# Transformer stack: gated attention, top-1 expert routing, cross-attention, factored feed-forward

A Trainium2 kernel in raw Bass, and a series of changes to it. Each change is traced through the code, then its result is given.

The kernel handles 2048 rows as 16 tiles of 128. `sweep_a` runs a lagged pipeline over these tiles with attention, a shared feed-forward and the routing; `sweep_b` runs 23 tiles of sorted rows through expert weights held in three `SLOT` buffers, picked by the entries of `TAB`. Meanwhile Pool and the PE expand a factored feed-forward into dense matrices, and four batches of cross-attention follow, with operands split into a high and a low part for the PE. Tensors reuse each other's space, and `f32r` allocates a twin tensor at the same offset for values stored in the PE's rounded format, which `rounded` reads back as F32. Each engine has its own instruction stream, and counted semaphores order them; Pool's later vector work counts itself on `pool`.

## The inputs

The reference program's inputs, by name, type and shape:

~~~text
x: float32 [4, 512, 256]
ctx_1024: float32 [4, 512, 256]
g_xattn: float32 [2]
g_ffn: float32 [2]
L0_xattn_Wq: float32 [256, 256]
L0_xattn_Wk: float32 [256, 256]
L0_xattn_Wv: float32 [256, 256]
L0_xattn_Wo: float32 [256, 256]
L0_ffn_w1s: float32 [256, 1024]
L0_ffn_w2s: float32 [256, 1024]
L0_ffn_w3s: float32 [1024, 256]
L0_ffn_W1: float32 [8, 256, 1024]
L0_ffn_W2: float32 [8, 256, 1024]
L0_ffn_W3: float32 [8, 1024, 256]
L0_ffn_Wg: float32 [256, 8]
L1_xattn_Wk: float32 [256, 256]
L1_xattn_Wv: float32 [256, 256]
L1_xattn_bv: float32 [256]
L1_xattn_Wq: float32 [256, 256]
L1_xattn_bq: float32 [256]
L1_xattn_Wo: float32 [256, 256]
L1_xattn_bo: float32 [256]
L1_ffn_W_exp: float32 [256, 1024]
L1_ffn_b_exp: float32 [1024]
L1_ffn_up_weights: float32 [10, 512, 2, 2]
L1_ffn_up_bias: float32 [1024]
L1_ffn_down_weights: float32 [10, 512, 2, 2]
L1_ffn_W_con: float32 [1024, 256]
L1_ffn_b_con: float32 [256]
L1_ffn_down_bias: float32 [256]
~~~

## The kernel

This version passes the check below. Parts that the changes do not touch are left out, as marked.

~~~python
from contextlib import ExitStack
import numpy as np
import concourse.bass as bass
from concourse import mybir
F32 = mybir.dt.float32
F32R = mybir.dt.float32r
I32 = mybir.dt.int32
U32 = mybir.dt.uint32
ALU = mybir.AluOpType
ACT = mybir.ActivationFunctionType
AX = mybir.AxisListType
P = 128
B, L, D = 4, 512, 256
T = B * L // P
TB = L // P
KD = D // P
NH = 16
DK = D // NH
F = 1024
KF = F // P
NE = 8
NT = T + NE - 1
SLOTS = 3
WS = 3 * KD * F
LOW, HIGH = 7, 3
EPS = 1e-5
def spread(v, axis, n):
    shape = list(v.shape)
    shape[axis] = n
    return v.broadcast_to(shape)
def build(nc, x, ctxT, gates, wq0, wkv0, wo0, wg, wexp, wk1, wv1, wq1, wo1, bv1, bq1, bo1,
          weT, be, upw, upb, dnw, wc, bc, db, out):
    with ExitStack() as ctx:
        start, twins = {}, {}
        def sb(name, shape, dt=F32):
            start[name] = (nc.sbuf_base + 31) // 32 * 32
            return ctx.enter_context(nc.sbuf_tensor(name, shape, dt))
        def f32r(v):
            t = v.tensor
            if t.name not in twins:
                twins[t.name] = nc.alloc_sbuf_tensor_at(t.name + "_r", list(t.shape), F32R, offset=start[t.name])
            return bass.AP(tensor=twins[t.name], offset=v.offset, ap=[list(a) for a in v.ap])
        def rounded(v):
            return f32r(v).bitcast(F32)
        def sem(name):
            return ctx.enter_context(nc.semaphore(name))
        xs = nc.dram_tensor("sorted_rows", (NT * P, D), F32).ap()
        ys = nc.dram_tensor("expert_rows", (NT * P, D), F32).ap()
        X = sb("X", [P, T, D])
        XN2 = sb("XN2", [P, T, D])
        SLOT = sb("SLOT", [P, SLOTS, WS])
# ... lines 52 to 54 left out
        WG = sb("WG", [P, KD, NE])
# ... lines 56 to 59 left out
        BIAS = sb("BIAS", [P, 4, D])
        BQ = sb("BQ", [P, KD])
        IDENT = sb("IDENT", [P, P])
        ABOVE = sb("ABOVE", [P, P])
        ONES = sb("ONES", [P, P])
        MHALF = sb("MHALF", [P, 1])
        GATE = sb("GATE", [P, 4])
        TG = sb("TG", [P, 4])
        IOTA8 = sb("IOTA8", [P, NE])
        IOTAM = sb("IOTAM", [P, T])
        IOTAT = sb("IOTAT", [1, NT])
        IOTAI = sb("IOTAI", [P, NE + T + NT], I32)
        PRODQ = sb("PRODQ", [P, DK * DK * NH])
        PRODV = sb("PRODV", [P, DK * DK * NH])
        SHARED = sb("SHARED", [P, 2 * F])
        CTX = SHARED[:, 0:2 * KD * P].rearrange("p (r k t) -> p r k t", r=2, k=KD)
        PR = SHARED[:, 2 * KD * P:2 * KD * P + 2 * D].rearrange("p (r d) -> p r d", r=2)
        KV = SHARED[:, 2 * KD * P + 2 * D:2 * F].rearrange("p (r d) -> p r d", r=2)
        XN = sb("XN", [P, D])
        XH = sb("XH", [P, D])
        XT = sb("XT", [P, KD, P])
        SC = sb("SC", [P, D])
        AO = sb("AO", [P, D])
        AT = sb("AT", [P, KD, P])
        X2T = sb("X2T", [P, KD, P])
        ST = sb("ST", [P, 2, 6])
        MV = sb("MV", [P, 2, 4])
        SM = sb("SM", [P, 2, DK])
        RI = sb("RI", [P, DK])
        LG = sb("LG", [P, NE])
        TOP = sb("TOP", [P, NE])
        TOPI = sb("TOPI", [P, NE], U32)
        TOPF = sb("TOPF", [P, 1])
        G = sb("G", [P, F])
        HA = sb("HA", [P, KF, P])
        OH = sb("OH", [P, T, NE])
        RANK = sb("RANK", [P, T, NE])
        LESS = sb("LESS", [P, NE, NE])
        CMP = sb("CMP", [P, NE * T])
        NTE = sb("NTE", [P, NE])
        BASE = sb("BASE", [P, NE])
        POSF = sb("POSF", [P, T])
        POS = sb("POS", [P, T], U32)
        EI = sb("EI", [1, NT])
        GE = sb("GE", [1, NT, NE])
        SUM2 = sb("SUM2", [1, SLOTS, NT])
        TAB = sb("TAB", [1, 1 + SLOTS, NT], I32)
        BASEI = sb("BASEI", [1, NE], I32)
        flatA = PRODQ[:, :]
        flatV = PRODV[:, :]
        XS = sb("XS", [P, 2, D])
        XST = sb("XST", [P, 2, KD, P])
        HB = SHARED[:, :].rearrange("p (r f) -> p r f", r=2)
        HBT = HA
        YS = sb("YS", [P, D])
        COEF = flatA.rearrange("p (r k c) -> p r k c", r=2, c=4)
        WEFF = flatA[:, 0:KD * F].rearrange("p (k f) -> p k f", k=KD)
        MDN = flatA[:, KD * F:2 * KD * F].rearrange("p (c d) -> p c d", c=KF)
        Z = flatV[:, 0:KF * D].rearrange("p (c d) -> p c d", c=KF)
        EB = flatV[:, KF * D:KF * D + 2 * F].rearrange("p (r f) -> p r f", r=2)
        W1P = D + 1
        x2 = XN2[:, :, :].rearrange("p t d -> p (t d)")
        RT = x2[:, 0:KF * W1P].rearrange("p (c d) -> p c d", c=KF)
        EC = x2[:, KF * W1P:KF * W1P + F]
        WET = sb("WET", [P, KF, W1P])
        CTXB = WET[:, :, :].rearrange("p c d -> p (c d)")[:, 0:KD * L].rearrange("p (k t) -> p k t", k=KD)
        HIC = sb("HIC", [P, 2, HIGH, 4, 4])
        UPB = sb("UPB", [P, KF])
        TMPH = sb("TMPH", [P, 4, W1P])
        TMP = TMPH[:, :, :].rearrange("p a b -> p (a b)")
        BH = sb("BH", [P, KF])
        sf = SLOT[:, :, :].rearrange("p s w -> p (s w)")
        at = [0]
        def part(n):
            at[0] += n
            return sf[:, at[0] - n:at[0]]
        XN3T = part(KD * L).rearrange("p (k t) -> p k t", k=KD)
        XN4T = part(KD * L).rearrange("p (k t) -> p k t", k=KD)
        QT = part(KD * L).rearrange("p (k t) -> p k t", k=KD)
        K1T = part(KD * L).rearrange("p (k t) -> p k t", k=KD)
        V1 = part(TB * D).rearrange("p (t d) -> p t d", t=TB)
        PS = part(2 * L).rearrange("p (r t) -> p r t", r=2)
        PT = part(L).rearrange("p (k t) -> p k t", k=TB)
        XNC = part(TB * D).rearrange("p (r d) -> p r d", r=TB)
        CC = part(D)
        CT = part(D).rearrange("p (k t) -> p k t", k=KD)
        H4 = part(KF * L).rearrange("p (c t) -> p c t", c=KF)
        TO = part(D)
        TY = part(D)
        YG = part(TB * D).rearrange("p (t d) -> p t d", t=TB)
        XN3TL, XN4TL, QTL, K1TL = [part(KD * L).rearrange("p (k t) -> p k t", k=KD) for _ in range(4)]
        PTL = part(L).rearrange("p (k t) -> p k t", k=TB)
        assert at[0] <= SLOTS * WS
        V1L = SHARED[:, 0:TB * D].rearrange("p (t d) -> p t d", t=TB)
        CTL = SHARED[:, TB * D:TB * D + D].rearrange("p (k t) -> p k t", k=KD)
        CTXL = WKV0[:, :, :].rearrange("p a b -> p (a b)").rearrange("p (k t) -> p k t", k=KD)
# ... lines 156 to 159 left out
        WEFFL = [G[:, :], HA[:, :, :].rearrange("p k t -> p (k t)")]
        MDNL = x2[:, 0:KF * D].rearrange("p (c d) -> p c d", c=KF)
        HF = [v.rearrange("p r d -> p (r d)") for v in (XS[:, :, :], XST[:, :, :, :].rearrange("p r k t -> p r (k t)"))]
        H4L = flatV.rearrange("p (c t) -> p c t", c=KF)
        NM = sb("NM", [P, 1])
        NMS = sb("NMS", [P, 2])
        SU = sb("SU", [P, 2])
        RC = sb("RC", [P, 1])
        STC = sb("STC", [P, TB, 6])
        MVC = sb("MVC", [P, TB, 2])
        VE = sb("VE", [P, TB])
        RS = sb("RS", [P, TB])
        BCD = sb("BCD", [P, D])
        PB = [ctx.enter_context(nc.psum_tensor(f"bank{i}", [P, 512], F32)) for i in range(8)]
# ... lines 174 to 197 left out
        e = {n: sem(n) for n in bnames}
        xs_in = [sem("xs_in0"), sem("xs_in1")]
        ys_out = sem("ys_out")
        pool = sem("pool")
        coef_in = [sem("coef_in0"), sem("coef_in1")]
        e_up = sem("e_up")
        rt_ps = sem("rt_ps")
        rt_sb = sem("rt_sb")
        rt_high = sem("rt_high")
        z_high = sem("z_high")
        wm_ps = sem("wm_ps")
        wm_high = sem("wm_high")
        wm_sb = sem("wm_sb")
        low_parts = sem("low_parts")
        ctx_split = sem("ctx_split")
        h4_high = sem("h4_high")
        h4_split = sem("h4_split")
        gathered = sem("gathered")
        x2_added = sem("x2_added")
# ... lines 217 to 226 left out
        LAG = 4
        PAUSE = 7
        def lag(j, par, n):
            m = par - n
            return j + m // 2, m % 2
        def sweep(eng, step, count, lags, start, ahead=0, pause=None, at_pause=None):
            def tiles(j, par, t):
                def of(n):
                    if t is not None and not 0 <= t - n < count:
                        return None
                    return lag(j, par, n)
# ... lines 238 to 249 left out
        def sweep_a(eng, step):
            sweep(eng, step, T, LAG, LAG // 2 + 1)
        def sweep_b(eng, step, at_pause=None):
            sweep(eng, step, NT, 2, 2, 2, PAUSE if at_pause else None, at_pause)
        def num(jp):
            return 2 * jp[0] + jp[1]
        def first(jp, n):
            return isinstance(jp[0], int) and num(jp) < n
        def ring_before(b, n):
            if isinstance(b, int) and b == 0:
                return n // 2
            return 9 * b - 6 + (n - 6 if isinstance(b, int) and b == B else n) // 2
        def norm_c(b):
            return 0 if isinstance(b, int) and b == 0 else 2 * b - 1
        def norm_d(b):
            return 2 * b - 1 if isinstance(b, int) and b == B else 2 * b
        def pair(v, r):
            return v[:, :, 2 * r * P:(2 * r + 2) * P].rearrange("p k (q t) -> p k q t", q=2)
        def flipped_bank(r):
            return PB[5 * r][:, :].rearrange("p (q k t) -> p k q t", q=2, k=KD)
        FOLD = [PB[n] for n in (6, 7, 1, 2)]
        def sweep_cd(eng, step):
            step(0, True, False, True)
            with eng.Fori(1, B - 1) as b:
                step(b, True, True, True)
            step(B - 1, True, True, False)
            step(B, False, True, False)
        @block.sync
        def _(sp):
            def load_tile(j, par):
                t = 2 * j + par
                if not (isinstance(j, int) and j == 0):
                    sp.wait_ge(tile_in[par], 32 * j)
                    sp.wait_ge(s["kv_done"], t - 1)
                sp.dma_start(X[:, t, :], x[bass.ds(t * P, P), :]).then_inc(tile_in[par], 16)
                sp.dma_start(CTX[:, par, :, :],
                             ctxT[:, bass.ds(t * P, P)].rearrange("(k p) t -> p k t", p=P))\
                    .then_inc(tile_in[par], 16)
            load_tile(0, 0)
            for w, src in ((WQ0, wq0), (WKV0, wkv0)):
                sp.dma_start(w[:, :, :], src.rearrange("(k p) n -> p k n", p=P)).then_inc(w_in, 16)
            load_tile(0, 1)
            for w, src in ((WO0, wo0), (WG, wg)):
                sp.dma_start(w[:, :, :], src.rearrange("(k p) n -> p k n", p=P)).then_inc(wg_in, 16)
            sp.dma_start(GATE[:, :], gates.partition_broadcast(P)).then_inc(wg_in, 16)
            sp.dma_start(SLOT[:, 2, :], wexp[NE]).then_inc(slot_in[2], 16)
            with sp.Fori(1, T // 2) as j:
                load_tile(j, 0)
                load_tile(j, 1)
            for w, src in ((WK1, wk1), (WV1, wv1), (WQ1, wq1), (WO1, wo1)):
                sp.dma_start(w[:, :, :], src.rearrange("(k p) n -> p k n", p=P)).then_inc(c_in, 16)
            for n, src in enumerate((bv1, bo1, bc, db)):
                sp.dma_start(BIAS[:, n, :], src.partition_broadcast(P)).then_inc(c_in, 16)
            with nc.allow_non_contiguous_dma("biases and coefficients by partition"):
                sp.dma_start(BQ[:, :], bq1.rearrange("(k p) -> p k", p=P)).then_inc(c_in, 16)
                sp.dma_start(UPB[:, :], upb.rearrange("(k p) -> p k", p=P)).then_inc(c_in, 16)
                for n, src in enumerate((upw, dnw)):
                    sp.dma_start(HIC[:, n, :, :, :], src[LOW:LOW + HIGH].rearrange(
                        "s (q p) c -> p s q c", p=P)).then_inc(c_in, 16)
                sp.dma_start(WET[:, :, 0:D], weT.rearrange("(c p) d -> p c d", p=P)).then_inc(c_in, 16)
                sp.dma_start(WET[:, :, D:W1P], be.rearrange("(c p o) -> p c o", p=P, o=1))\
                    .then_inc(c_in, 16)
            sp.dma_start(SLOT[:, 0, :], wexp[0]).then_inc(slot_in[0], 16)
            sp.dma_start(SLOT[:, 1, :], wexp[1]).then_inc(slot_in[1], 16)
            sp.wait_ge(s["y_done"], T)
            sp.dma_start(SLOT[:, 2, :], wexp[2]).then_inc(slot_in[2], 16)
            sp.wait_ge(tables, 1)
            for n in range(SLOTS, NE):
                base = sp.value_load(BASEI[0:1, n - 2:n - 1], min_val=1, max_val=NT + 1)
                sp.wait_ge(slot_uses, base)
                sp.dma_start(SLOT[:, n % SLOTS, :], wexp[n]).then_inc(slot_in[n % SLOTS], 16)
            sp.wait_ge(rt_ps, KF)
            def load_ctx(b):
                sp.dma_start(CTXB, ctxT[:, bass.ds(b * L, L)].rearrange("(k p) t -> p k t", p=P))\
                    .then_inc(ctx_in, 16)
            load_ctx(0)
            def outputs(b):
                for q in range(TB):
                    tile = b * TB + q
                    sp.wait_ge(c["fin_ready"], tile + 1)
                    sp.dma_start(out[bass.ds(tile * P, P), :], X[:, tile, :]).then_inc(stored, 16)
            def context_used(b):
                for n in (2, 3):
                    sp.wait_ge(ring_free[n % 2], ring_before(b, n) + 1)
# ... lines 334 to 343 left out
        def _(gp):
# ... lines 345 to 358 left out
            for r0 in range(0, NT, T):
                n = min(T, NT - r0)
                gp.dma_start(xs[r0 * P:(r0 + n) * P, :].rearrange("(t p) d -> p t d", p=P),
                             PRODV[:, 0:n * D].rearrange("p (t d) -> p t d", t=n)).then_inc(zeroed, 16)
            def step(of):
                if (t3 := of(3)) is not None:
                    gp.wait_ge(s["ln2_eps"], num(t3) + 1)
                    gp.tensor_tensor(MV[:, 1, 3:4], MV[:, 1, 2:3], MHALF[:, :], ALU.pow)\
                        .then_inc(s["ln2_rstd"], 1)
                if (t0 := of(0)) is not None:
                    gp.wait_ge(s["ln1_eps"], num(t0) + 1)
                    gp.tensor_tensor(MV[:, 0, 3:4], MV[:, 0, 2:3], MHALF[:, :], ALU.pow)\
                        .then_inc(s["ln1_rstd"], 1)
                if (t1 := of(1)) is not None:
                    n, par = num(t1), t1[1]
                    gp.wait_ge(s["exp_done"], n + 1)
                    gp.wait_ge(s["kv_sb"], n + 1)
                    if first(t1, 1):
                        gp.wait_ge(zeroed, 32)
                    for hf in range(2):
                        if not first(t1, 1):
                            gp.wait_ge(s["av_read"], 2 * (n - 1) + hf + 1)
                        H2 = NH // 2
                        o = PRODV[:, :].rearrange("p (f i h j) -> p f i h j", f=2, i=DK, h=H2)[:, hf]
                        pr = spread(PR[:, par, :].rearrange("p (i o j) -> p i o j", i=DK, o=1), 2, H2)
                        v = KV[:, par, D + hf * H2 * DK:D + (hf + 1) * H2 * DK]
                        v = spread(v.rearrange("p (o h j) -> p o h j", o=1, j=DK), 1, DK)
                        gp.tensor_tensor(o, pr, v, ALU.mult).then_inc(s["av_prod"], 1)
                        gp.wait_ge(s["av_prod"], 2 * n + hf + 1)
                        gp.tensor_tensor(o[:, :, :, 0:DK // 2], o[:, :, :, 0:DK // 2], o[:, :, :, DK // 2:DK],
                                         ALU.add).then_inc(s["av_half"], 1)
            sweep_a(gp, step)
            gp.wait_ge(zeroed, 32)
            gp.wait_ge(pos_ready, 1)
            gp.wait_ge(s["xn2_kept"], T)
# ... lines 394 to 396 left out
            done = [0]
            def run(ins):
                done[0] += 1
                ins.then_inc(pool, 1)
            def settle():
                gp.wait_ge(pool, done[0])
            stages = [(0, upw, k) for k in range(LOW)] + [(1, dnw, k) for k in reversed(range(LOW))]
            def load_coef(n):
# ... lines 405 to 412 left out
            load_coef(1)
            gp.dma_start(Z, wc.rearrange("(c p) d -> p c d", p=P)).then_inc(zeroed, 16)
            bufs = [EB[:, 0, :], EB[:, 1, :], EC]
            def low(n, src, dst):
                down, _, k = stages[n]
                w = 2 ** k
                a, b = (src.rearrange("p (n two w) -> p n two w", two=2, w=w)[:, :, i, :] for i in (0, 1))
                oa, ob = (dst.rearrange("p (n two w) -> p n two w", two=2, w=w)[:, :, i, :] for i in (0, 1))
                cf = [COEF[:, n % 2, :, i].rearrange("p (n w) -> p n w", w=w) for i in range(4)]
                if down:
                    cf[1], cf[2] = cf[2], cf[1]
                t = [TMP[:, i * F // 2:(i + 1) * F // 2].rearrange("p (n w) -> p n w", w=w) for i in range(2)]
                gp.wait_ge(coef_in[n % 2], 16 * (n // 2 + 1))
                settle()
                run(gp.tensor_tensor(oa, a, cf[0], ALU.mult))
                run(gp.tensor_tensor(t[0], b, cf[1], ALU.mult))
                run(gp.tensor_tensor(ob, a, cf[2], ALU.mult))
                run(gp.tensor_tensor(t[1], b, cf[3], ALU.mult))
                settle()
                if n + 2 < len(stages):
                    load_coef(n + 2)
                run(gp.tensor_tensor(oa, oa, t[0], ALU.add))
                run(gp.tensor_tensor(ob, ob, t[1], ALU.add))
            def eye(dst):
                settle()
                run(gp.memset(dst, 0.0))
                settle()
                v = dst.rearrange("p (c m) -> p c m", c=KF)
                run(gp.affine_select(out=v, in_=v, compare_op=ALU.not_equal, fill=1.0, base=0,
                                     pattern=[[0, KF], [-1, P]], channel_multiplier=1))
            def high(n, m, width, stage):
                bit = stage
                for q in range(4):
                    c0 = ((q >> bit) << (bit + 1)) | (q & ((1 << bit) - 1))
                    c1 = c0 | (1 << bit)
                    cf = [HIC[:, n, stage, q, i:i + 1] for i in range(4)]
                    if n:
                        cf[1], cf[2] = cf[2], cf[1]
                    settle()
                    for i, (src, k) in enumerate(((c0, 0), (c1, 1), (c0, 2), (c1, 3))):
                        run(gp.tensor_scalar(TMPH[:, i, 0:width], m[:, src, :], cf[k], None, ALU.mult))
                    settle()
                    run(gp.tensor_tensor(m[:, c0, :], TMPH[:, 0, 0:width], TMPH[:, 1, 0:width], ALU.add))
                    run(gp.tensor_tensor(m[:, c1, :], TMPH[:, 2, 0:width], TMPH[:, 3, 0:width], ALU.add))
            eye(bufs[0])
            for n in range(LOW):
                low(n, bufs[n % 2], bufs[1 - n % 2])
            settle()
            gp.nop().then_inc(e_up, 1)
            eye(bufs[0])
            order = [0, 2]
            for n in range(LOW):
                low(LOW + n, bufs[order[n % 2]], bufs[order[1 - n % 2]])
            gp.wait_ge(c_in, 16 * 14)
            gp.wait_ge(zeroed, 48)
            for st in reversed(range(HIGH)):
                high(1, Z, D, st)
            settle()
            gp.nop().then_inc(z_high, 1)
            gp.wait_ge(rt_sb, KF)
            for st in range(HIGH):
                high(0, RT, W1P, st)
            settle()
            run(gp.tensor_tensor(BH[:, :], RT[:, :, D], UPB[:, :], ALU.add))
            settle()
            gp.nop().then_inc(rt_high, 1)
            def split(full, lo):
                settle()
                run(gp.tensor_copy(f32r(lo), full))
                settle()
                run(gp.tensor_tensor(f32r(lo), full, rounded(lo), ALU.subtract))
                settle()
                run(gp.tensor_tensor(f32r(full), full, rounded(lo), ALU.subtract))
            def flat(v):
                return v.rearrange("p k t -> p (k t)")
            def split_ctx(b):
                gp.wait_ge(ctx_in, 16 * b + 16)
                split(flat(CTXB), flat(CTXL))
                settle()
                gp.nop().then_inc(ctx_split, 1)
            split_ctx(0)
            gp.wait_ge(ys_out, 16 * NT)
            def gather(b):
                if b:
                    gp.wait_ge(x2_added, TB * b)
                for q in range(TB):
                    t = TB * b + q
                    gp.indirect_dma_start(out=YG[:, q, :], out_offset=None, in_=ys,
                                          in_offset=bass.IndirectOffsetOnAxis(ap=POS[:, t:t + 1], axis=0))\
                        .then_inc(gathered, 16)
# ... lines 503 to 519 left out
        def _(pe):
            def product(dst, lhs, rhs, chunks, signal=None):
                for k in range(chunks):
                    last = pe.matmul(dst, lhs(k), rhs(k), start=(k == 0), stop=(k == chunks - 1))
                if signal is not None:
                    last.then_inc(signal, 1)
            def flip(bank, src, signal, n=KD):
                for k in range(n):
                    last = pe.transpose(bank[:, k * P:(k + 1) * P], src[:, k * P:(k + 1) * P], IDENT[:, :])
                last.then_inc(signal, 1)
# ... lines 530 to 534 left out
            def up_half(t3, hf):
                n = 2 * num(t3) + hf
                for bank, w, done, free in ((PB[6], W1, "h1_done", "gelu_done"),
# ... lines 538 to 540 left out
                    for q in range(4):
                        m = 4 * hf + q
                        product(bank[:, q * P:(q + 1) * P], lambda k: w[:, k, m * P:(m + 1) * P],
                                lambda k: X2T[:, k, :], KD, s[done] if q == 3 else None)
            def step(of):
                t0, t3, t4 = of(0), of(3), of(4)
                if t3 is not None:
# ... lines 548 to 604 left out
                last.then_inc(rank_ps, 1)
                for t in range(T):
                    last = pe.matmul(PB[4][:, 0:NE], ONES[:, :], OH[:, t, :], start=(t == 0), stop=(t == T - 1))
                last.then_inc(rank_ps, 1)
            sweep_a(pe, step)
            pe.wait_ge(tables, 1)
            pe.wait_ge(s["y_added"], T)
            def step_b(of):
                t0, t1, t2 = of(0), of(1), of(2)
                if t2 is not None:
                    n2 = num(t2)
                    for r, free in enumerate(("hT_a", "hT_d")):
                        pe.wait_ge(e["b_mult"], 2 * n2 + 1 + r)
                        if not first(t2, 1):
                            pe.wait_ge(e[free], n2)
                        flip(PB[5 + r], HB[:, t2[1], r * 512:(r + 1) * 512], e["hT_done"], 4)
                if t0 is not None:
                    n = num(t0)
                    pe.wait_ge(xs_in[t0[1]], 16 * t0[0] + 16)
                    if not first(t0, 1):
                        pe.wait_ge(e["sT_sb"], n)
                    flip(PB[0], XS[:, t0[1], :], e["sT_done"])
                if t1 is not None:
                    n = num(t1)
                    slot, *counts = [pe.value_load(TAB[0:1, r, bass.ds(n, 1)], min_val=lo, max_val=hi)
                                     for r, (lo, hi) in enumerate([(0, SLOTS - 1)] + SLOTS * [(16, 64)])]
                    for k in range(SLOTS):
                        pe.wait_ge(slot_in[k], counts[k])
                    pe.wait_ge(e["sT_sb"], n + 1)
                    for hf in range(2):
                        for bank, at, done, free in ((PB[1 + hf], 0, "b_h1", "b_gelu"),
                                                     (PB[3 + hf], KD * F, "b_h2", "b_mult")):
                            if not first(t1, 1):
                                pe.wait_ge(e[free], 2 * n + hf - 1)
                            product(bank[:, :], lambda k: XST[:, t1[1], k, :],
                                    lambda k: SLOT[:, bass.ds(slot, 1), at + k * F + hf * 512:
                                                   at + k * F + hf * 512 + 512].rearrange("p o f -> p (o f)"),
                                    KD, e[done])
                if t2 is not None:
                    slot = pe.value_load(TAB[0:1, 0, bass.ds(n2, 1)], min_val=0, max_val=SLOTS - 1)
                    pe.wait_ge(e["hT_a"], n2 + 1)
                    pe.wait_ge(e["hT_d"], n2 + 1)
                    if not first(t2, 1):
                        pe.wait_ge(e["by_sb"], n2)
                    product(PB[7][:, 0:D], lambda k: HBT[:, k, :],
                            lambda k: SLOT[:, bass.ds(slot, 1), 2 * KD * F + k * D:
                                           2 * KD * F + (k + 1) * D].rearrange("p o f -> p (o f)"),
                            KF, slot_uses)
            def fold_up():
                pe.wait_ge(e_up, 1)
                pe.wait_ge(c_in, 16 * 14)
                pe.wait_ge(e["sT_sb"], 2 * PAUSE)
                pe.wait_ge(e["by_sb"], 2 * PAUSE - 2)
                for m in range(KF):
                    if m >= 2:
                        pe.wait_ge(rt_sb, m - 1)
                    product(PB[0 if m % 2 == 0 else 7][:, 0:W1P], lambda k: EB[:, 1, m * P:(m + 1) * P],
                            lambda k: WET[:, m, :], 1, rt_ps)
                pe.wait_ge(rt_sb, KF)
# ... lines 664 to 677 left out
            def flipped(g):
                pe.wait_ge(c["c_xT_sb"], 2 * g + 2)
# ... lines 680 to 691 left out
            def values(r):
                def make(bank, full):
                    for h in range(2):
                        q = 2 * r + h
# ... lines 696 to 711 left out
            def keys_values(b):
                pe.wait_ge(ctx_split, b + 1)
                for m in range(KD):
                    fill(b, m, wide(WK1, WK1L, m, CTXB, CTXL))
# ... lines 716 to 787 left out
            def fold_down():
# ... lines 789 to 803 left out
                pe.wait_ge(wm_sb, 2 * KF)
            pe.wait_ge(c_in, 16 * 14)
            fold_down()
            pe.wait_ge(low_parts, 3 * 4 * KD)
            keys_values(0)
            for r in range(2):
# ... lines 810 to 815 left out
            def step(of):
                t0, t1, t3, t4 = of(0), of(1), of(3), of(4)
                def gelu(hf):
                    n = 2 * num(t4) + hf
                    act.wait_ge(s["h1_done"], n + 1)
                    if not first(t4, 1):
                        act.wait_ge(s["mult_done"], n - 1)
                    act.activation(G[:, hf * 512:(hf + 1) * 512], PB[6][:, :], ACT.Gelu)\
                        .then_inc(s["gelu_done"], 1)
                if t4 is not None:
                    gelu(0)
                if t3 is not None:
                    act.wait_ge(s["aT_done"], num(t3) + 1)
                    act.activation(AT[:, :, :].rearrange("p k t -> p (k t)"), PB[3][:, 0:D], ACT.Copy)\
                        .then_inc(s["aT_sb"], 1)
                if t4 is not None:
                    gelu(1)
                if t0 is not None:
                    n = num(t0)
                    act.wait_ge(s["kv_done"], n + 1)
                    if not first(t0, 2):
                        act.wait_ge(s["qk_prod"], n - 1)
                        act.wait_ge(s["av_prod"], 2 * n - 2)
                    act.activation(KV[:, t0[1], :], PB[4][:, :], ACT.Copy).then_inc(s["kv_sb"], 1)
                if t1 is not None:
                    n1 = num(t1)
                    act.wait_ge(s["shifted"], n1 + 1)
                    if not first(t1, 2):
                        act.wait_ge(s["av_prod"], 2 * n1 - 2)
                        act.wait_ge(s["sums"], n1 - 1)
                    act.activation(PR[:, t1[1], :], SC[:, :], ACT.Exp, scale=float(DK) ** -0.5)\
                        .then_inc(s["exp_done"], 1)
                if t3 is not None:
                    act.wait_ge(s["x2T_done"], num(t3) + 1)
                    act.activation(X2T[:, :, :].rearrange("p k t -> p (k t)"), PB[3][:, 0:D], ACT.Copy)\
                        .then_inc(s["x2T_sb"], 1)
                if t0 is not None:
                    act.wait_ge(s["xT_done"], num(t0) + 1)
                    act.activation(XT[:, :, :].rearrange("p k t -> p (k t)"), PB[0][:, 0:D], ACT.Copy)\
                        .then_inc(s["xT_sb"], 1)
                if t3 is not None:
                    act.activation(XN2[:, num(t3), :], XH[:, :], ACT.Copy).then_inc(s["xn2_kept"], 1)
            sweep_a(act, step)
            def load_rows(jp):
                act.dma_start(XS[:, jp[1], :], xs[bass.ds(num(jp) * P, P), :]).then_inc(xs_in[jp[1]], 16)
# ... lines 861 to 863 left out
            def step_b(of):
                t0, t1, t2 = of(0), of(1), of(2)
                if t2 is not None:
                    n2 = num(t2)
                    act.wait_ge(e["hT_done"], 2 * n2 + 1)
                    act.activation(HBT[:, 0:4, :].rearrange("p k t -> p (k t)"), PB[5][:, :], ACT.Copy)\
                        .then_inc(e["hT_a"], 1)
                if t0 is not None:
                    n = num(t0)
                    act.wait_ge(e["sT_done"], n + 1)
                    act.activation(XST[:, t0[1], :, :].rearrange("p k t -> p (k t)"), PB[0][:, 0:D], ACT.Copy)\
                        .then_inc(e["sT_sb"], 1)
                    if not isinstance(n, int) or n + 2 < NT:
                        load_rows((t0[0] + 1, t0[1]))
                if t1 is not None:
                    n = num(t1)
                    for hf in range(2):
                        act.wait_ge(e["b_h1"], 2 * n + hf + 1)
                        if not first(t1, 1):
                            act.wait_ge(e["b_mult"], 2 * n + hf - 1)
                        act.activation(G[:, hf * 512:(hf + 1) * 512], PB[1 + hf][:, :], ACT.Gelu)\
                            .then_inc(e["b_gelu"], 1)
                if t2 is not None:
                    act.wait_ge(slot_uses, n2 + 2)
                    if not first(t2, 1):
                        act.wait_ge(ys_out, 16 * n2)
                    act.activation(YS[:, :], PB[7][:, 0:D], ACT.Copy).then_inc(e["by_sb"], 1)
                    act.wait_ge(e["by_sb"], n2 + 1)
                    act.dma_start(ys[bass.ds(n2 * P, P), :], YS[:, :]).then_inc(ys_out, 16)
            def fold_up():
                act.wait_ge(scattered, 16 * T)
                for m in range(KF):
                    act.wait_ge(rt_ps, m + 1)
                    act.activation(RT[:, m, :], PB[0 if m % 2 == 0 else 7][:, 0:W1P], ACT.Copy)\
                        .then_inc(rt_sb, 1)
# ... lines 899 to 903 left out
            def copies(g, r, dst):
                act.wait_ge(c["c_xT"], TB * g + 2 * r + 2)
                act.activation(f32r(pair(dst, r)), flipped_bank(r), ACT.Copy).then_inc(c["c_xT_hi"], 1)
# ... lines 907 to 979 left out
        def _(dve):
# ... lines 981 to 984 left out
            def step(of):
                t0, t1, t2, t3, t4 = of(0), of(1), of(2), of(3), of(4)
                if t1 is not None:
# ... lines 988 to 991 left out
                    dve.tensor_tensor(
                        prod,
                        spread(PB[1][:, 0:D].rearrange("p (i o h) -> p i o h", i=DK, o=1), 2, DK),
                        spread(KV[:, par, 0:D].rearrange("p (o j h) -> p o j h", o=1, j=DK), 1, DK),
                        ALU.mult).then_inc(s["qk_prod"], 1)
                if t4 is not None:
                    if isinstance(t4[0], int) and num(t4) == T - 1:
# ... lines 999 to 1008 left out
                if t3 is not None:
# ... lines 1010 to 1013 left out
                    dve.scalar_tensor_tensor(X[:, n3, :], PB[5][:, 0:D], TG[:, 0:1], X[:, n3, :],
                                             ALU.mult, ALU.add).then_inc(s["x1_ready"], 1)
                if t0 is not None:
                    n0 = num(t0)
# ... lines 1018 to 1030 left out
                if t1 is not None:
                    dve.wait_ge(s["rowmax"], n + 1)
                    dve.tensor_tensor(SC[:, :].rearrange("p (i j) -> p i j", i=DK),
                                      SC[:, :].rearrange("p (i j) -> p i j", i=DK),
                                      spread(SM[:, 0, :].rearrange("p (i o) -> p i o", o=1), 2, DK),
                                      ALU.subtract).then_inc(s["shifted"], 1)
                for tt, r, nm in ((t3, 1, "ln2"), (t0, 0, "ln1")):
                    if tt is not None:
# ... lines 1039 to 1041 left out
                if t2 is not None:
                    n2 = num(t2)
                    dve.wait_ge(s["exp_done"], n2 + 1)
                    dve.tensor_reduce(SM[:, 1, :], PR[:, t2[1], :].rearrange("p (i j) -> p i j", i=DK),
                                      AX.X, ALU.add).then_inc(s["sums"], 1)
                if t3 is not None:
# ... lines 1048 to 1051 left out
                    dve.tensor_scalar(XH[:, :], X[:, n3, :], MV[:, 1, 0:1], MV[:, 1, 3:4],
                                      ALU.subtract, ALU.mult).then_inc(s["xn2_ready"], 1)
                if t0 is not None:
                    dve.wait_ge(s["ln1_rstd"], n0 + 1)
                    if not first(t0, 1):
                        dve.wait_ge(s["xT_done"], n0)
                    dve.tensor_scalar(XN[:, :], X[:, n0, :], MV[:, 0, 0:1], MV[:, 0, 3:4],
                                      ALU.subtract, ALU.mult).then_inc(s["xn_ready"], 1)
                if t2 is not None:
                    dve.wait_ge(s["sums"], n2 + 1)
                    dve.reciprocal(RI[:, :], SM[:, 1, :]).then_inc(s["recip"], 1)
                    if not first(t2, 1):
                        dve.wait_ge(s["aT_done"], n2)
                    aov = AO[:, :].rearrange("p (i h) -> p i h", i=DK)
                    for hf in range(2):
                        H2 = NH // 2
                        dve.wait_ge(s["av_half"], 2 * n2 + hf + 1)
                        dve.tensor_reduce(
                            aov[:, :, hf * H2:(hf + 1) * H2],
# ... lines 1071 to 1075 left out
                if t2 is not None:
                    dve.wait_ge(s["av_read"], 2 * n2 + 2)
                    dve.wait_ge(s["recip"], n2 + 1)
                    dve.tensor_tensor(aov, aov, spread(RI[:, :].rearrange("p (i o) -> p i o", o=1), 2, NH),
                                      ALU.mult).then_inc(s["a_ready"], 1)
                if t3 is not None:
                    hold(s["lg_sb"], n3 + 1)
                    dve.max(TOP[:, :], LG[:, :]).then_inc(s["top_ok"], 1)
                if t4 is not None:
                    n4 = num(t4)
                    dve.wait_ge(s["y_done"], n4 + 1)
                    dve.scalar_tensor_tensor(X[:, n4, :], PB[2][:, 0:D], TG[:, 2:3], X[:, n4, :],
                                             ALU.mult, ALU.add).then_inc(s["y_added"], 1)
                if t3 is not None:
                    if first(t3, 1):
# ... lines 1091 to 1096 left out
                    dve.tensor_scalar(OH[:, n3, :], IOTA8[:, :], TOPF[:, :], None, ALU.is_equal)\
                        .then_inc(s["oh_ok"], 1)
            def mult(t, hf):
                n = 2 * num(t) + hf
                dve.wait_ge(s["gelu_done"], n + 1)
# ... lines 1102 to 1111 left out
                def row(v, n, parts=P):
                    return spread(v.rearrange("p (o e) -> p o e", o=1), 1, n)
                def col(v, n):
                    return spread(v.rearrange("p (e o) -> p e o", o=1), 2, n)
                def grid(v, a):
                    return v.rearrange("p (a b) -> p a b", a=a)
# ... lines 1118 to 1143 left out
            sweep_a(dve, step)
            def step_b(of):
                t1, t2 = of(1), of(2)
                if t2 is not None:
                    n = num(t2)
                    dve.wait_ge(e["hT_done"], 2 * n + 2)
                    dve.tensor_copy(HBT[:, 4:8, :].rearrange("p k t -> p (k t)"), PB[6][:, :])\
                        .then_inc(e["hT_d"], 1)
                if t1 is not None:
                    n = num(t1)
                    for hf in range(2):
                        dve.wait_ge(e["b_gelu"], 2 * n + hf + 1)
                        dve.wait_ge(e["b_h2"], 2 * n + hf + 1)
                        if not first(t1, 2):
                            dve.wait_ge(e["hT_done"], 2 * n - 2)
                        dve.tensor_tensor(HB[:, t1[1], hf * 512:(hf + 1) * 512], PB[3 + hf][:, :],
                                          G[:, hf * 512:(hf + 1) * 512], ALU.mult).then_inc(e["b_mult"], 1)
            def split_weights():
                dve.wait_ge(c_in, 16 * 14)
                n = 0
                for w, los in ((WK1, WK1L), (WV1, WV1L), (WQ1, WQ1L), (WO1, WO1L)):
                    for k in range(KD):
                        full, lo = w[:, k, :], los[k]
                        dve.tensor_copy(f32r(lo), full).then_inc(low_parts, 1)
                        dve.wait_ge(low_parts, 3 * n + 1)
                        dve.tensor_tensor(f32r(lo), full, rounded(lo), ALU.subtract).then_inc(low_parts, 1)
                        dve.wait_ge(low_parts, 3 * n + 2)
                        dve.tensor_tensor(f32r(full), full, rounded(lo), ALU.subtract).then_inc(low_parts, 1)
                        n += 1
            sweep_b(dve, step_b, split_weights)
            dve.wait_ge(c_in, 16 * 14)
            dve.tensor_tensor(BCD[:, :], BIAS[:, 2, :], BIAS[:, 3, :], ALU.add).then_inc(bcd_ready, 1)
            def lower(lo, value, high, done):
                dve.tensor_tensor(f32r(lo), value, rounded(high), ALU.subtract).then_inc(done, 1)
            for n in range(KF):
                k, m0 = n // 4, 2 * (n % 4)
                dve.wait_ge(wm_high, n + 1)
                lower(WEFFL[k][:, m0 * P:(m0 + 2) * P], FOLD[n % 4][:, 0:2 * P],
                      WEFF[:, k, m0 * P:(m0 + 2) * P], wm_sb)
            for m in range(KF):
                dve.wait_ge(wm_high, KF + m + 1)
                lower(MDNL[:, m, :], FOLD[m % 4][:, 0:D], MDN[:, m, :], wm_sb)
            def lower_ring(b, n, lo, high):
                dve.wait_ge(ring_high[n % 2], 3 * b + n // 2 + 1)
                lower(lo, PB[6 + n % 2][:, :], high, ring_free[n % 2])
            def lower_keys(b):
                for m in range(KD):
                    lower_ring(b, m, K1TL[:, m, :], K1T[:, m, :])
# ... lines 1192 to 1196 left out
            def lower_queries(b):
                for m in range(KD):
                    dve.wait_ge(ring_high[m % 2], 3 * b + 3)
                    dve.scalar_tensor_tensor(f32r(QTL[:, m, :]), PB[6 + m % 2][:, :], BQ[:, m:m + 1],
                                             rounded(QT[:, m, :]), ALU.add, ALU.subtract).then_inc(ring_free[m % 2], 1)
            def lower_rows(g, dst, lo):
                for r in range(2):
                    dve.wait_ge(c["c_xT_hi"], 2 * g + r + 1)
# ... lines 1205 to 1219 left out
            def norm_rows(t0, g):
# ... lines 1221 to 1223 left out
                for q in range(TB):
                    dve.tensor_scalar(XNC[:, q, :], X[:, t0 + q, :], MVC[:, q, 0:1], RS[:, q:q + 1],
                                      ALU.subtract, ALU.mult).then_inc(c["c_xn"], 1)
            def finish(b, q):
                m = TB * b - TB + q
# ... lines 1229 to 1235 left out
            def next_rows(b):
                dve.wait_ge(gathered, 16 * TB * b + 16 * TB)
                for q in range(TB):
                    dve.scalar_tensor_tensor(X[:, TB * b + q, :], YG[:, q, :], TG[:, 2:3], X[:, TB * b + q, :],
                                             ALU.mult, ALU.add).then_inc(x2_added, 1)
                hold(x2_added, TB * b + TB)
                norm_stats(TB * b, norm_c(b))
# ... lines 1243 to 1318 left out
def kernel(x, ctx_1024, g_xattn, g_ffn, L0_xattn_Wq, L0_xattn_Wk, L0_xattn_Wv, L0_xattn_Wo,
# ... lines 1320 to 1325 left out
    def by_dim(w):
        return np.asarray(w).reshape(NH, DK, D).transpose(2, 1, 0).reshape(D, D)
    def chunks(w):
        w = np.asarray(w)
        return w.reshape(w.shape[0] // P, P, w.shape[1]).transpose(1, 0, 2).reshape(P, -1)
# ... lines 1331 to 1352 left out
    args = [nc.dram_tensor(k, v.shape, mybir.dt.from_np(v.dtype), kind="ExternalInput").ap()
            for k, v in arrays.items()]
    out = nc.dram_tensor("out", (B * L, D), F32, kind="ExternalOutput").ap()
# ... lines 1356 to 1359 left out
~~~

## The check

Each version is built for the chip and then run in the instruction-level simulator with its race detector on. The run must end, and the outputs must be finite and agree with the reference within bounds. A version can fail by a data race (a PSUM bank conflict among them), a semaphore race, a deadlock, NaN or inf, wrong values, a read of memory that it has not written, or a refusal by the build. The simulator fills memory that was never written with NaN and refuses most reads of bytes that still belong to an earlier tile.

## Change 1, to the kernel above

This one passes the check and is taken as given; a later change starts from it.

~~~diff
--- before.py
+++ after.py
@@ -611,8 +611,13 @@
             pe.wait_ge(s["y_added"], T)
             def step_b(of):
                 t0, t1, t2 = of(0), of(1), of(2)
+                if t1 is not None:
+                    n = num(t1)
+                    slot, *counts = [pe.value_load(TAB[0:1, r, bass.ds(n, 1)], min_val=lo, max_val=hi)
+                                     for r, (lo, hi) in enumerate([(0, SLOTS - 1)] + SLOTS * [(16, 64)])]
                 if t2 is not None:
                     n2 = num(t2)
+                    slot2 = pe.value_load(TAB[0:1, 0, bass.ds(n2, 1)], min_val=0, max_val=SLOTS - 1)
                     for r, free in enumerate(("hT_a", "hT_d")):
                         pe.wait_ge(e["b_mult"], 2 * n2 + 1 + r)
                         if not first(t2, 1):
~~~

## Change 2, to the kernel above

~~~diff
--- before.py
+++ after.py
@@ -1174,7 +1174,7 @@
             dve.wait_ge(c_in, 16 * 14)
             dve.tensor_tensor(BCD[:, :], BIAS[:, 2, :], BIAS[:, 3, :], ALU.add).then_inc(bcd_ready, 1)
             def lower(lo, value, high, done):
-                dve.tensor_tensor(f32r(lo), value, rounded(high), ALU.subtract).then_inc(done, 1)
+                dve.tensor_tensor(f32r(lo), value, high, ALU.subtract).then_inc(done, 1)
             for n in range(KF):
                 k, m0 = n // 4, 2 * (n % 4)
                 dve.wait_ge(wm_high, n + 1)
~~~

The DVE helper `lower` now subtracts `high` read directly, where it read `rounded(high)` before, for every caller. Two things are to be checked: whether the plain view of `high` returns the rounded bytes stored through its `f32r` twin, and whether the callers' waits, such as `wm_high` and `ring_high`, order that read after the store.

The first caller on the DVE is the loop `for n in range(KF)`, whose `high` is `WEFF[:, k, m0 * P:(m0 + 2) * P]`, a view of `PRODQ` through `flatA`. The kernel above, which passes the check, reads this operand as `rounded(high)`, that is through the twin `PRODQ_r`. For that read to be accepted, the bytes must belong to `PRODQ_r` by then. The bare `high` names `PRODQ` instead, at the same offset.

For n = 0, `dve.wait_ge(wm_high, n + 1)` needs one increment before the read, and `lower_ring` waits for `ring_high[n % 2]` to reach `3 * b + n // 2 + 1`. Neither wait is altered, so the order is what it was.

The read fails by ownership. The `WEFF` loop stands ahead of the `MDN` loop and of the calls through `lower_ring`, so its first pass, on columns 0 to 255 of `WEFF`, is met first. The simulator refuses a read through `PRODQ` of bytes that belong to `PRODQ_r`. On a chip both names give the same address and 4-byte words, and no harm would follow.

Verdict: it reads memory that it has not written, or goes out of bounds.

Result: the version read memory that it had not written, or went out of bounds.

~~~text
RuntimeError: Attempt to read data for sbuf tensor PRODQ (id: 29) accessed memory that's potentially conflicting with
  - PRODQ_r_4308 (line 41, 
~~~

## Change 3, on top of change 1

This one passes the check and is taken as given; later changes start from it.

~~~diff
--- before.py
+++ after.py
@@ -121,6 +121,7 @@
         x2 = XN2[:, :, :].rearrange("p t d -> p (t d)")
         RT = x2[:, 0:KF * W1P].rearrange("p (c d) -> p c d", c=KF)
         EC = x2[:, KF * W1P:KF * W1P + F]
+        TMPZ = x2[:, 0:4 * D].rearrange("p (a d) -> p a d", a=4)
         WET = sb("WET", [P, KF, W1P])
         CTXB = WET[:, :, :].rearrange("p c d -> p (c d)")[:, 0:KD * L].rearrange("p (k t) -> p k t", k=KD)
         HIC = sb("HIC", [P, 2, HIGH, 4, 4])
@@ -204,6 +205,7 @@
         rt_ps = sem("rt_ps")
         rt_sb = sem("rt_sb")
         rt_high = sem("rt_high")
+        z_first = sem("z_first")
         z_high = sem("z_high")
         wm_ps = sem("wm_ps")
         wm_high = sem("wm_high")
@@ -267,6 +269,12 @@
             return v[:, :, 2 * r * P:(2 * r + 2) * P].rearrange("p k (q t) -> p k q t", q=2)
         def flipped_bank(r):
             return PB[5 * r][:, :].rearrange("p (q k t) -> p k q t", q=2, k=KD)
+        def high_pair(n, bit, q):
+            c0 = ((q >> bit) << (bit + 1)) | (q & ((1 << bit) - 1))
+            cf = [HIC[:, n, bit, q, i:i + 1] for i in range(4)]
+            if n:
+                cf[1], cf[2] = cf[2], cf[1]
+            return c0, c0 | (1 << bit), cf
         FOLD = [PB[n] for n in (6, 7, 1, 2)]
         def sweep_cd(eng, step):
             step(0, True, False, True)
@@ -441,13 +449,8 @@
                 run(gp.affine_select(out=v, in_=v, compare_op=ALU.not_equal, fill=1.0, base=0,
                                      pattern=[[0, KF], [-1, P]], channel_multiplier=1))
             def high(n, m, width, stage):
-                bit = stage
                 for q in range(4):
-                    c0 = ((q >> bit) << (bit + 1)) | (q & ((1 << bit) - 1))
-                    c1 = c0 | (1 << bit)
-                    cf = [HIC[:, n, stage, q, i:i + 1] for i in range(4)]
-                    if n:
-                        cf[1], cf[2] = cf[2], cf[1]
+                    c0, c1, cf = high_pair(n, stage, q)
                     settle()
                     for i, (src, k) in enumerate(((c0, 0), (c1, 1), (c0, 2), (c1, 3))):
                         run(gp.tensor_scalar(TMPH[:, i, 0:width], m[:, src, :], cf[k], None, ALU.mult))
@@ -464,8 +467,8 @@
             for n in range(LOW):
                 low(LOW + n, bufs[order[n % 2]], bufs[order[1 - n % 2]])
             gp.wait_ge(c_in, 16 * 14)
-            gp.wait_ge(zeroed, 48)
-            for st in reversed(range(HIGH)):
+            gp.wait_ge(z_first, 6 * 4)
+            for st in reversed(range(HIGH - 1)):
                 high(1, Z, D, st)
             settle()
             gp.nop().then_inc(z_high, 1)
@@ -490,7 +493,6 @@
                 split(flat(CTXB), flat(CTXL))
                 settle()
                 gp.nop().then_inc(ctx_split, 1)
-            split_ctx(0)
             gp.wait_ge(ys_out, 16 * NT)
             def gather(b):
                 if b:
@@ -646,13 +648,12 @@
                                                    at + k * F + hf * 512 + 512].rearrange("p o f -> p (o f)"),
                                     KD, e[done])
                 if t2 is not None:
-                    slot = pe.value_load(TAB[0:1, 0, bass.ds(n2, 1)], min_val=0, max_val=SLOTS - 1)
                     pe.wait_ge(e["hT_a"], n2 + 1)
                     pe.wait_ge(e["hT_d"], n2 + 1)
                     if not first(t2, 1):
                         pe.wait_ge(e["by_sb"], n2)
                     product(PB[7][:, 0:D], lambda k: HBT[:, k, :],
-                            lambda k: SLOT[:, bass.ds(slot, 1), 2 * KD * F + k * D:
+                            lambda k: SLOT[:, bass.ds(slot2, 1), 2 * KD * F + k * D:
                                            2 * KD * F + (k + 1) * D].rearrange("p o f -> p (o f)"),
                             KF, slot_uses)
             def fold_up():
@@ -1163,19 +1164,35 @@
                             dve.wait_ge(e["hT_done"], 2 * n - 2)
                         dve.tensor_tensor(HB[:, t1[1], hf * 512:(hf + 1) * 512], PB[3 + hf][:, :],
                                           G[:, hf * 512:(hf + 1) * 512], ALU.mult).then_inc(e["b_mult"], 1)
+                t0 = of(0)
+                if t0 is not None and first(t0, 4):
+                    if num(t0) == 0:
+                        dve.wait_ge(c_in, 16 * 14)
+                        dve.wait_ge(zeroed, 48)
+                    first_stage(num(t0))
+            def split(n, full, lo):
+                dve.tensor_copy(f32r(lo), full).then_inc(low_parts, 1)
+                dve.wait_ge(low_parts, 3 * n + 1)
+                dve.tensor_tensor(f32r(lo), full, rounded(lo), ALU.subtract).then_inc(low_parts, 1)
+                dve.wait_ge(low_parts, 3 * n + 2)
+                return dve.tensor_tensor(f32r(full), full, rounded(lo), ALU.subtract)
             def split_weights():
                 dve.wait_ge(c_in, 16 * 14)
-                n = 0
-                for w, los in ((WK1, WK1L), (WV1, WV1L), (WQ1, WQ1L), (WO1, WO1L)):
+                for i, (w, los) in enumerate(((WK1, WK1L), (WV1, WV1L), (WQ1, WQ1L), (WO1, WO1L))):
                     for k in range(KD):
-                        full, lo = w[:, k, :], los[k]
-                        dve.tensor_copy(f32r(lo), full).then_inc(low_parts, 1)
-                        dve.wait_ge(low_parts, 3 * n + 1)
-                        dve.tensor_tensor(f32r(lo), full, rounded(lo), ALU.subtract).then_inc(low_parts, 1)
-                        dve.wait_ge(low_parts, 3 * n + 2)
-                        dve.tensor_tensor(f32r(full), full, rounded(lo), ALU.subtract).then_inc(low_parts, 1)
-                        n += 1
+                        split(KD * i + k, w[:, k, :], los[k]).then_inc(low_parts, 1)
+            def first_stage(q):
+                c0, c1, cf = high_pair(1, HIGH - 1, q)
+                for i, (src, k) in enumerate(((c0, 0), (c1, 1), (c0, 2), (c1, 3))):
+                    dve.tensor_scalar(TMPZ[:, i, :], Z[:, src, :], cf[k], None, ALU.mult).then_inc(z_first, 1)
+                dve.wait_ge(z_first, 6 * q + 4)
+                dve.tensor_tensor(Z[:, c0, :], TMPZ[:, 0, :], TMPZ[:, 1, :], ALU.add).then_inc(z_first, 1)
+                dve.tensor_tensor(Z[:, c1, :], TMPZ[:, 2, :], TMPZ[:, 3, :], ALU.add).then_inc(z_first, 1)
+                dve.wait_ge(z_first, 6 * q + 6)
             sweep_b(dve, step_b, split_weights)
+            dve.wait_ge(ctx_in, 16)
+            split(4 * KD, CTXB.rearrange("p k t -> p (k t)"), CTXL.rearrange("p k t -> p (k t)"))\
+                .then_inc(ctx_split, 1)
             dve.wait_ge(c_in, 16 * 14)
             dve.tensor_tensor(BCD[:, :], BIAS[:, 2, :], BIAS[:, 3, :], ALU.add).then_inc(bcd_ready, 1)
             def lower(lo, value, high, done):
~~~

## Change 4, on top of change 3

~~~diff
--- before.py
+++ after.py
@@ -633,8 +633,6 @@
                     flip(PB[0], XS[:, t0[1], :], e["sT_done"])
                 if t1 is not None:
                     n = num(t1)
-                    slot, *counts = [pe.value_load(TAB[0:1, r, bass.ds(n, 1)], min_val=lo, max_val=hi)
-                                     for r, (lo, hi) in enumerate([(0, SLOTS - 1)] + SLOTS * [(16, 64)])]
                     for k in range(SLOTS):
                         pe.wait_ge(slot_in[k], counts[k])
                     pe.wait_ge(e["sT_sb"], n + 1)
~~~

The second load of `slot` and `counts` in the `t1` block of the PE's `step_b` is removed, leaving the one at the head of the step. Two things are to be checked: whether `slot` and `counts` from the head still hold tile `t1`'s entries when the `slot_in` waits and products use them, and whether the registers live across the step, `slot2` included, fit the PE.

The head loads rows 0 to 3 of `TAB` at `n = num(t1)` into `slot` and `counts`, under the same test `t1 is not None` as the later block. Between the two, the `t2` part binds `n2` and `slot2`, and the `t0` part binds `n = num(t0)`; neither binds `slot` or `counts`. The `t1` block then sets `n = num(t1)` again for its other waits. `pe.wait_ge(slot_in[k], counts[k])` and the four products thus use the entries of tile `t1`, read behind `pe.wait_ge(tables, 1)`.

In the version it starts from, a full step makes nine loads: four and `slot2` at the head, then four more. At its `slot_in` waits it holds the reloaded `slot` and three `counts` beside `slot2`, which the last product still needs: five values. After the diff a full step makes five loads, and the same five values are alive from the head to the `t1` block. Neither the peak nor the number of loads rises, and the last product still indexes with `slot2`.

Verdict: it passes the check.

Result: the version passed the check.

## Change 5, on top of change 3

~~~diff
--- before.py
+++ after.py
@@ -633,8 +633,6 @@
                     flip(PB[0], XS[:, t0[1], :], e["sT_done"])
                 if t1 is not None:
                     n = num(t1)
-                    slot, *counts = [pe.value_load(TAB[0:1, r, bass.ds(n, 1)], min_val=lo, max_val=hi)
-                                     for r, (lo, hi) in enumerate([(0, SLOTS - 1)] + SLOTS * [(16, 64)])]
                     for k in range(SLOTS):
                         pe.wait_ge(slot_in[k], counts[k])
                     pe.wait_ge(e["sT_sb"], n + 1)
@@ -648,6 +646,7 @@
                                                    at + k * F + hf * 512 + 512].rearrange("p o f -> p (o f)"),
                                     KD, e[done])
                 if t2 is not None:
+                    slot = pe.value_load(TAB[0:1, 0, bass.ds(n2, 1)], min_val=0, max_val=SLOTS - 1)
                     pe.wait_ge(e["hT_a"], n2 + 1)
                     pe.wait_ge(e["hT_d"], n2 + 1)
                     if not first(t2, 1):
~~~

The second load of `slot` and `counts` in the PE's `t1` block is removed, and a load of `slot` for `n2` is added in the last `t2` block, whose product indexes with `slot2`. Two things are to be checked: whether the `t1` products use tile `t1`'s `slot` despite the later rebinding, and whether the PE's registers suffice for the loads that remain in each step.

The head binds `slot` and `counts` from `TAB` at `num(t1)`, and the `t2` and `t0` parts between it and the `t1` block bind neither name. In the `t1` block the lambda reads `slot` when it is called, and `product` calls `rhs(k)` inside its own loop while it issues each matmul. All of that block's matmuls are issued before the last `t2` block binds `slot` to the entry of `n2`. The next step with a `t1` binds `slot` at its head again. The rebinding reaches no `t1` product, and the `t2` product names `slot2`.

A full step of the version it starts from makes nine loads: five at the head and four in the `t1` block. Here it makes six: five at the head and one at the end. At the `slot_in` waits five values are needed, `slot`, three `counts` and `slot2`, the same as in that version. At the end `slot2` is still needed, and the new `slot` has no reader. The demand on registers does not exceed what that version already holds.

Verdict: it passes the check.

Result: the version passed the check.
